# A change to a kernel

A Trainium2 kernel in Tile for eight cores. Each change is traced through the code before it is run; then its result is given, and at the end why.

## The inputs

From the reference program:

~~~python
kernel_name = 'mk_conv_preact_d2_conv_nhwc32_3b29c3'
_drawn_inputs = setup_float32
def setup_float32(seed: int = 0):
    np.random.seed(seed)
    _w = jnp.asarray
    def _rec_inputs():
        import jax
        import jax.numpy as jnp
        _gk = jax.random.key(0)
        x = -7.109e-05 + 0.9999 * jax.random.normal(jax.random.fold_in(_gk, 1), (8, 512, 512, 32), jnp.float32)
        return x
    x = _rec_inputs()
    def _L0_conv_setup():
        import jax, jax.numpy as jnp
        import numpy as np
        B, H, Wd, C = (8, 512, 512, 32)
        MODES = 32
        key = jax.random.key(0)
        k1, k2 = jax.random.split(key)
        x = jax.random.normal(k1, (B, H, Wd, C), dtype=jnp.float32)
        scale = (2.0 / (C + C)) ** 0.5
        W = jax.random.normal(k2, (MODES, MODES, C, C), dtype=jnp.float32) * scale
        return {'x': x, 'W': W}
    _L0_conv_all = _L0_conv_setup()
    _L0_conv_in = {k: v for k, v in _L0_conv_all.items() if k in ('W', )}
    del _L0_conv_all
    def _L1_conv_setup():
        import jax, jax.numpy as jnp
        import numpy as np
        from jax import lax
        K = 5
        PAD = K - 1
        PAD_L = PAD // 2
        PAD_R = PAD - PAD_L
        def _mvcnn_down(inputs, w, b):
            kernel = jnp.transpose(w[:, :, 0, :], (1, 0, 2))
            def conv_row(x):
                return lax.conv_general_dilated(x, kernel, window_strides=(1,), padding=[(PAD_L, PAD_R)], dimension_numbers=('NWC', 'WIO', 'NWC'))
            rows = jnp.transpose(inputs, (1, 0, 2, 3))
            def step(carry, row):
                x = row + carry
                r = jax.nn.relu(conv_row(x) + b)
                return (r, r)
            init = jnp.zeros_like(rows[0])
            _, out_rows = lax.scan(step, init, rows)
            return jnp.transpose(out_rows, (1, 0, 2, 3))
        key = jax.random.key(0)
        k1, k2 = jax.random.split(key)
        B, H, W, C = (16, 256, 256, 32)
        inputs = jax.random.normal(k1, (B, H, W, C), dtype=jnp.float32)
        w = jax.random.normal(k2, (C, K, 1, C), dtype=jnp.float32) * 0.05
        b = jnp.zeros((C,), dtype=jnp.float32)
        return {'inputs': inputs, 'w': w, 'b': b}
    _L1_conv_all = _L1_conv_setup()
    _L1_conv_in = {k: v for k, v in _L1_conv_all.items() if k in ('w', 'b', )}
    del _L1_conv_all
    return {
        "x": x,
        "L0_conv_W": _L0_conv_in["W"],
        "L1_conv_w": _L1_conv_in["w"],
        "L1_conv_b": _L1_conv_in["b"],
    }
def setup_float32(seed=0):
    import zlib
    import numpy as np
    out = dict(_drawn_inputs(seed))
    spreads = {'L1_conv_b': (0.0, 0.1)}
    factors = {}
    for name, (base, spread) in spreads.items():
        noise = np.random.default_rng([zlib.crc32(name.encode()), seed]).standard_normal(out[name].shape)
        drawn = base * np.exp(spread * noise) if base else spread * noise
        out[name] = jnp.asarray(drawn.astype(out[name].dtype))
    for name, factor in factors.items():
        out[name] = (out[name] * factor).astype(out[name].dtype)
    return out
def setup_inputs():
    return {k: jnp.asarray(v).astype(jnp.bfloat16) for k, v in setup_float32(0).items()}
~~~

## The kernel

This version passes the check below.

~~~python
import numpy as np
import ml_dtypes
from concourse import mybir
import concourse.bass as bass
from concourse.libnrt import logical_to_physical_core_id, get_dma_mask_from_physical
BF = mybir.dt.bfloat16
FP = mybir.dt.float32
ALU = mybir.AluOpType
ACTF = mybir.ActivationFunctionType
ET = mybir.EngineType
H = 512
N = 512 * 512
CR = 4
NCH = H // CR
RING = 4
SLOTS = 5
ND = 4
UR = 32
TB = 8
NPRE0, NPRE = 2, 8
DEPTH = 2
EPS = 1e-5
def input_shard_spec():
    return {
        "x": (("core_a", "core_b", "hbm"), None, None, None),
        "L0_conv_W": (("core_a", "core_b", "hbm"), None, None, None),
    }
def _consts():
    b16 = ml_dtypes.bfloat16
    k = np.arange(32)
    t = np.arange(512)
    ang = 2 * np.pi * ((t[:, None] * k[None, :]) % 512) / 512.0
    cos, sin = np.cos(ang), np.sin(ang)
    F = np.stack([cos, -sin], -1).reshape(4, 128, 64).transpose(1, 0, 2)
    Gre = np.stack([cos, -sin], -1)
    Gim = np.stack([sin, cos], -1)
    G = np.stack([Gre, Gim], 1).reshape(4, 128, 2, 64).transpose(1, 0, 2, 3)
    a = np.where(k == 0, 1.0, 2.0) / N
    Rt = np.concatenate([(cos * a).T, (sin * a).T], 0)
    Rt = Rt.reshape(64, 64, 2, 4).transpose(0, 2, 1, 3)
    E = np.stack([cos, -sin], -1).reshape(512, 64).T
    E2 = np.zeros((128, 2, 512))
    E2[:64, 0] = E
    E2[64:, 1] = E
    I = np.eye(128)
    c = np.arange(128) % 32
    D = (c[:, None] == c[None, :]).astype(float)
    A = (c[:, None] // 2 == c[None, :] // 2).astype(np.float32) / (2.0 * N)
    J = np.zeros((128, 64))
    J[2 * k + 1, 2 * k] = -1.0
    J[2 * k, 2 * k + 1] = 1.0
    JE = J[:64] @ E[:, :UR]
    JE = np.concatenate([JE, JE], 0)
    cb = lambda v: np.ascontiguousarray(v.reshape(v.shape[0], -1)).astype(b16)
    keep = np.concatenate([cb(E2), cb(I)], 1)
    return keep, np.concatenate([cb(F), cb(G), cb(D), cb(J), cb(JE)], 1), cb(Rt), A
def kernel(tc, ins, outs):
    nc = tc.nc
    x, W, cw, cbias = ins["x"], ins["L0_conv_W"], ins["L1_conv_w"], ins["L1_conv_b"]
    out = outs[0]
    PE, ACT, DVE, SP, g = nc.tensor, nc.scalar, nc.vector, nc.sync, nc.gpsimd
    ost = nc.alloc_sbuf_tensor("ost", [128, RING, 512], BF)
    rcv = [nc.alloc_sbuf_tensor(f"rcv{i}", [128, 7, 512], BF) for i in range(SLOTS)]
    ready = nc.alloc_semaphore("ready")
    sent = [nc.alloc_semaphore(f"sent{i}") for i in range(RING)]
    arrive = [nc.alloc_semaphore(f"arrive{i}") for i in range(SLOTS)]
    credit = [nc.alloc_semaphore(f"credit{i}") for i in range(SLOTS)]
    csent = nc.alloc_semaphore("csent")
    stored = nc.alloc_semaphore("stored")
    dsem = tc.alloc_semaphore("dsem", fresh=True)
    keep_np, big_np, rt_np, f32_np = _consts()
    keep_d = nc.inline_tensor(keep_np, "ckeep")
    big_d = nc.inline_tensor(big_np, "cbig")
    rt_d = nc.inline_tensor(rt_np, "crt")
    f32_d = nc.inline_tensor(f32_np, "cf32")
    import contextlib
    with contextlib.ExitStack() as st:
        cpool = st.enter_context(tc.sbuf_pool(name="const", bufs=1))
        xpool = st.enter_context(tc.sbuf_pool(name="x", bufs=1))
        keep = cpool.tile([128, keep_np.shape[1]], BF, name="keep")
        E2 = keep[:, 0:1024].rearrange("p (a b) -> p a b", a=2)
        I = keep[:, 1024:1152]
        ones_t = cpool.tile([128, 128], BF, name="ones")
        ones = ones_t[:]
        W3 = cpool.tile([128, 3, 128], BF, name="W3")
        kapD = cpool.tile([128, 128], BF, name="kapD")
        bb = cpool.tile([128, 1], BF, name="bb")
        bf = cpool.tile([128, 1], FP, name="bf")
        sm = [cpool.tile([128, 8], FP, name=f"sm{i}") for i in range(4)]
        sct = cpool.tile([128, 24], FP, name="sct")
        sc = [sct[:, i:i + 1] for i in range(24)]
        S2 = cpool.tile([128, 128], BF, name="S2")
        hib = cpool.tile([128, 1], BF, name="hib")
        uL = [cpool.tile([128, 76], BF, name=f"uL{i}") for i in range(2)]
        uR = [cpool.tile([128, 76], BF, name=f"uR{i}") for i in range(2)]
        epool = st.enter_context(tc.sbuf_pool(name="early", bufs=1))
        xbt = [epool.tile([128, 4096], BF, name="xb0")]
        rrp = st.enter_context(tc.sbuf_pool(name="rr", bufs=2))
        ptmp = tc.sbuf_pool(name="tmpc", bufs=1)
        flat = lambda t: t.rearrange("p a b -> p (a b)")
        wmine = flat(rcv[4][:, 0:2])
        Ysb = flat(rcv[4][0:64, 2:4])
        XB = flat(rcv[3][:, 0:4]).rearrange("p (a b c d) -> p a b c d", a=8, b=32, c=4)
        junk = rcv[3][:, 4]
        Yd = rcv[2][:, 4].rearrange("p (a b c) -> p a b c", a=8, b=32)
        Agg, diag, onesf = [rcv[2][:, i, 0:256].bitcast(FP) for i in range(3)]
        Z = flat(ost[:]).rearrange("p (r k c) -> p r k c", r=2, k=32)
        xt = {}
        xv = x[0].rearrange("(hc h) w c -> hc h (w c)", h=128)
        x0p = [xpool.tile([128, 8192], BF, name=f"x0p{i}") for i in range(2)]
        for wc in range(4):
            xt[0, wc] = x0p[wc // 2][:, (wc % 2) * 4096:(wc % 2) * 4096 + 4096]
            for hc in range(1, 4):
                xt[hc, wc] = xpool.tile([128, 4096], BF, name=f"x{hc}_{wc}")[:]
        tp_ = ptmp.__enter__()
        big = tp_.tile([128, 256], BF, name="big")[:]
        bg2 = flat(rcv[0][:, 0:2])[:, 0:big_np.shape[1] - 256]
        Rt = tp_.tile([64, 2, 64, 4], BF, name="Rt")
        F = big[:, 0:256].rearrange("p (a b) -> p a b", a=4)
        G = bg2[:, 0:512].rearrange("p (a r b) -> p a r b", a=4, r=2)
        D = bg2[:, 512:640]
        J = bg2[:, 640:704]
        JE = bg2[:, 704:704 + UR]
        wq = W3[:].rearrange("p a b -> p (a b)")[:, 0:160]
        M3 = rcv[0][:, 2, 0:384].rearrange("p (a b) -> p a b", a=3)
        short = [flat(rcv[3][:, 5:7]), flat(rcv[1][:, 0:2])]
        def load(wc, hc):
            SP.dma_start(out=xt[hc, wc], in_=xv[hc, :, wc * 4096:(wc + 1) * 4096])
        pW = tc.sbuf_pool(name="pW", bufs=1, side="right")
        Wsb = pW.__enter__().tile([128, 8, 1024], BF, name="Wsb")
        pa = tc.sbuf_pool(name="pa", bufs=1)
        pap = pa.__enter__()
        SP.dma_start(out=big, in_=big_d[:, 0:256])
        def loads(wc):
            for hc in range(4):
                load(wc, hc)
            if wc == 0:
                SP.dma_start(out=bg2, in_=big_d[:, 256:])
                SP.dma_start(out=keep[:], in_=keep_d[:, :])
            if wc == 3:
                SP.dma_start(out=Rt[:].rearrange("p a b c -> p (a b c)"), in_=rt_d[:, :])
        loads(0)
        st.enter_context(tc.manual_schedule(engines={ET.Pool}))
        for k in range(4):
            g.dma_start(out=wq[32 * k:32 * k + 32, :], in_=cw.rearrange("i k o c -> i (k o c)"))
            g.dma_start(out=bb[32 * k:32 * k + 32, :], in_=cbias.rearrange("(c o) -> c o", o=1))
        for k in range(4):
            g.dma_start(out=wmine[32 * k:32 * k + 32, :].rearrange("c (x d) -> c x d", d=32), in_=W[k].rearrange("x c d -> c x d"))
        g.dma_start(out=Agg, in_=f32_d[:, :])
        za = ACT.partition_id() >> 4
        zs = SP.partition_id() >> 4
        pid = SP.partition_id()
        st.enter_context(tc.manual_schedule(engines={ET.PE, ET.Activation, ET.DVE}))
        def grp(name, i):
            e = str(i.ins.engine)
            other = {"EngineType.Activation": "EngineType.DVE", "EngineType.DVE": "EngineType.Activation"}[e]
            tc.declare_no_dep(i.ins, group=name + other, reason="disjoint parts")
            tc.add_to_no_dep_group(name + e, i.ins)
        DVE.memset(ones, 1.0)
        for i in range(4):
            DVE.memset(sm[i][:], 0.0)
        for t in uL + uR:
            DVE.memset(t[:], 0.0)
        eps = sc[23]
        DVE.memset(eps, EPS)
        DVE.memset(flat(rcv[3][:, 0:4]), 0.0)
        def build_m3():
            DVE.memset(M3.rearrange("p a b -> p (a b)"), 0.0)
            DVE.tensor_copy(out=bf[:], in_=bb[:])
            for s in (-1, 0, 1):
                for ri in range(4):
                    for ro in range(4):
                        k = 4 * s + ri - ro + 2
                        if 0 <= k < 5:
                            DVE.tensor_copy(out=M3[32 * ri:32 * ri + 32, s + 1, 32 * ro:32 * ro + 32], in_=wq[32 * ri:32 * ri + 32, 32 * k:32 * k + 32])
        psX = tc.psum_pool(name="psX", bufs=1)
        ppx = psX.__enter__()
        X = ppx.tile([128, 8, 64], FP, name="X")
        SS = ppx.tile([128, 2], FP, name="st")
        psA = tc.psum_pool(name="psA", bufs=1)
        pp = psA.__enter__()
        state = {"ss": True, "x": True}
        def ssmm(s):
            for j in range(8):
                PE.matmul(SS[:, 0:1], lhsT=s[:, j * 128:(j + 1) * 128], rhs=ones[:, 0:1], start=state["ss"], stop=True, skip_group_check=True)
                state["ss"] = False
        uw = pap.tile([128, 1024], BF, name="sq", bufs=4)[:, 0:512]
        DVE.memset(uw, 0.0)
        wt = pp.tile([128, 16, UR], FP, name="xtp")
        for i in range(10):
            PE.matmul(wt[:].rearrange("p a b -> p (a b)"), lhsT=ones, rhs=uw, start=True, stop=True, skip_group_check=True)
        def stage2(wc, Z, mid=None):
            PE.matmul(SS[0:32, 1:2], lhsT=Z[:, 0, 0, :], rhs=ones[:, 0:1], start=False, stop=True, skip_group_check=True)
            for gg in range(8):
                if mid is not None and gg == 6:
                    mid()
                for ri in range(2):
                    PE.matmul(X[:, gg, :], lhsT=Z[:, ri, 4 * gg:4 * gg + 4, :].rearrange("p a b -> p (a b)"), rhs=G[:, wc, ri, :],
                              start=state["x"], stop=True, skip_group_check=True)
                    state["x"] = False
        nvar1, s1, is1, Nm = sc[2:6]
        V1, m1 = sct[:, 0:2], sc[1]
        st1 = None
        def norm1_stats():
            nonlocal st1
            DVE.tensor_copy(out=sm[0][:, 0:1], in_=SS[:, 0:1])
            DVE.tensor_copy(out=sm[0][0:32, 1:2], in_=SS[0:32, 1:2])
            st1 = ppx.tile([128, 2], FP, name="st")
            PE.matmul(st1[:], lhsT=Agg[:], rhs=sm[0][:, 0:2], start=True, stop=True)
        xb0 = xbt[0][:].rearrange("p (r q) -> p r q", q=128)
        def xtr(bk):
            t = pp.tile([128, 16, UR], FP, name="xtp")
            for i in range(16):
                q = 16 * bk + i
                PE.matmul(t[:, i], lhsT=xt[0, q // 32][:, (q % 32) * 128:(q % 32 + 1) * 128], rhs=I[:, 0:UR], start=(i == 0), stop=True, skip_group_check=True)
            return t
        def xte(bk, t):
            ACT.copy(xb0[:, :, 16 * bk:16 * bk + 16].rearrange("p r q -> p q r"), t[:])
        xtsteps = {(1, 1): 0, (1, 2): 1, (1, 3): 2, (2, 1): 3, (2, 2): 4, (2, 3): 5, (3, 1): 6, (3, 2): 7}
        pendz, pends = None, None
        for wc in range(4):
            zt = [pp.tile([128, 8, 64], FP, name="z", bufs=5) for _ in range(4)]
            for hc in range(4):
                def zmm(c0):
                    for c in range(c0, c0 + 8):
                        PE.matmul(zt[c // 8][:, c % 8, :], lhsT=xt[hc, wc][:, c::32], rhs=F[:, hc, :], start=(hc == 0 and c % 8 == 0), stop=True, skip_group_check=True)
                last = wc == 3 and hc == 3
                def sq(qt):
                    s = pap.tile([128, 1024], BF, name="sq", bufs=4)[:] if qt < 2 or last else short[qt - 2]
                    src = xt[hc, wc][:, qt * 1024:(qt + 1) * 1024]
                    if qt == 1 or (qt == 3 and not last):
                        ACT.activation(s, src, ACTF.Square)
                    else:
                        DVE.tensor_tensor(out=s, in0=src, in1=src, op=ALU.mult)
                    return s
                def add(a, b):
                    DVE.tensor_tensor(out=a, in0=a, in1=b, op=ALU.add)
                if wc == 2 and hc == 0:
                    build_m3()
                sqs = [sq(qt) for qt in range(4)]
                if not last:
                    add(sqs[0], sqs[2])
                    add(sqs[1], sqs[3])
                zmm(0)
                zmm(8)
                if hc == 0 and wc < 3:
                    loads(wc + 1)
                if pends:
                    ssmm(pends[0])
                zmm(16)
                if pends:
                    ssmm(pends[1])
                pends = sqs
                zmm(24)
                if (wc, hc) in xtsteps:
                    bk = xtsteps[wc, hc]
                    xte(bk, xtr(bk))
                if last:
                    def evac(b):
                        src = zt[b][:].rearrange("p c (k r) -> p r k c", r=2)
                        dst = Z[:, :, :, 8 * b:8 * b + 8]
                        if b < 3:
                            grp("Zw", ACT.copy(dst, src))
                        else:
                            grp("Zw", DVE.tensor_copy(out=dst, in_=src))
                    for b in range(4):
                        evac(b)
                    ssmm(sqs[0])
                    ssmm(sqs[1])
                    ssmm(sqs[2])
                    ssmm(sqs[3])
                    stage2(wc, Z, norm1_stats)
                else:
                    if pendz is not None and hc == 0:
                        stage2(*pendz)
                        pendz = None
                    if hc == 3:
                        for b in range(4):
                            src = zt[b][:].rearrange("p c (k r) -> p r k c", r=2)
                            dst = Z[:, :, :, 8 * b:8 * b + 8]
                            if b % 2 == 0:
                                ACT.copy(dst, src)
                            else:
                                DVE.tensor_copy(out=dst, in_=src)
                        pendz = (wc, Z)
        with tc.collective(replica_groups=[list(range(8))], shared_outs=[Wsb[:]], sems=1) as cc:
            (recv,) = cc.sems
            g.keepalive_nop([g.lower_ap(xt[3, 3])])
            cc.remote_dma_broadcast_einops(Wsb[:], wmine, remote_sem=recv, repeat="R p f -> S p R f")
            cc.wait_inc(recv, 16, acquire=[Wsb[:]])
        DVE.tensor_copy(out=V1, in_=st1[:])
        DVE.scalar_tensor_tensor(out=nvar1, in0=m1, scalar=m1, in1=V1[:, 0:1], op0=ALU.mult, op1=ALU.subtract)
        ACT.activation(is1, nvar1, ACTF.Sqrt, bias=eps, scale=-1.0)
        DVE.tensor_scalar(out=Nm, in0=m1, scalar1=float(N), scalar2=None, op0=ALU.mult)
        DVE.reciprocal(out=s1, in_=is1)
        psA.__exit__(None, None, None)
        psB = tc.psum_pool(name="psB", bufs=1)
        pp = psB.__enter__()
        def bank():
            return pp.tile([128, 512], FP, name="b", bufs=6)
        def warm(n):
            t = bank()
            for i in range(n):
                PE.matmul(t[:, 0:128], lhsT=ones, rhs=ones, start=True, stop=True, skip_group_check=True)
        warm(24)
        for hf in range(2):
            for j in range(4):
                q = slice(32 * j, 32 * j + 32)
                src = X[q, 4 * hf:4 * hf + 4].rearrange("p g (k r) -> p (g k) r", r=2)
                dst = XB[q, 4 * hf:4 * hf + 4, :, j, :].rearrange("p g k r -> p (g k) r")
                if j % 2 == 0:
                    grp("XBw", DVE.tensor_scalar(out=dst, in0=src, scalar1=s1[q], scalar2=None, op0=ALU.mult))
                else:
                    grp("XBw", ACT.activation(dst, src, ACTF.Copy, scale=s1[q]))
            if hf == 0:
                i_ = DVE.tensor_scalar(out=XB[0:32, 0, 0, 0, 0:1], in0=X[0:32, 0, 0:1], scalar1=Nm[0:32], scalar2=s1[0:32], op0=ALU.subtract, op1=ALU.mult)
                tc.add_to_no_dep_group("XBwEngineType.DVE", i_.ins)
        pa.__exit__(None, None, None)
        pd = tc.sbuf_pool(name="pd", bufs=1)
        pdp = pd.__enter__()
        P = [pdp.tile([64, 8, 64], BF, name=f"P{i}") for i in range(4)]
        U = pdp.tile([64, 32, UR], BF, name="U")
        DVE.memset(onesf, 1.0)
        def extract(t, dst, b, eng, j, gn):
            q = slice(32 * j, 32 * j + 32)
            s = t[q].rearrange("p (g k f e) -> p g k f e", g=2, k=8, f=4)[:, :, :, j, :]
            d = dst[q, :, 16 * b:16 * b + 16].rearrange("p k (g e) -> p g k e", e=8)
            if eng == "A":
                grp(gn, ACT.copy(d, s))
            else:
                grp(gn, DVE.tensor_copy(out=d, in_=s))
        Ydf = Yd.rearrange("p k y r -> p k (y r)")
        for b in range(4):
            t = bank()
            for i in range(2):
                for kg in range(8):
                    gg = 2 * b + i
                    PE.matmul(t[:, i * 256 + kg * 32:i * 256 + kg * 32 + 32], lhsT=Wsb[:, gg, kg * 128:(kg + 1) * 128],
                              rhs=XB[:, gg, 4 * kg:4 * kg + 4].rearrange("p a b c -> p (a b c)"), start=True, stop=True, skip_group_check=True)
            for j in range(4):
                extract(t, Ydf, b, "DADA"[j], j, "Ydw")
        pW.__exit__(None, None, None)
        pdT = tc.sbuf_pool(name="pT", bufs=1, side="right")
        pdTp = pdT.__enter__()
        T = [pdTp.tile([128, 32, 128], BF, name=f"T{i}") for i in range(2)]
        XDp = bank()
        xbv = XB.rearrange("p g (k f) y r -> p k f g (y r)", f=4)
        for j in range(4):
            PE.matmul(XDp[32 * j:32 * j + 32, :], lhsT=D[:, 32 * j:32 * j + 32], rhs=xbv[:, :, j], start=True, stop=True, skip_group_check=True)
        Yp = [bank(), bank()]
        for kg in range(8):
            PE.matmul(Yp[kg // 4][0:64, 128 * (kg % 4):128 * (kg % 4) + 128], lhsT=Yd[:, kg].rearrange("p y r -> p (y r)"), rhs=I, start=True, stop=True, skip_group_check=True)
        Yf = Ysb
        ACT.copy(Yf[:, 0:512], Yp[0][0:64])
        ACT.copy(Yf[:, 512:1024], Yp[1][0:64])
        y2 = Yd.rearrange("p k y r -> p (k y r)")
        xd2 = XDp[:]
        S = sm[1]
        DVE.scalar_tensor_tensor(out=S[0:32, 4:5], in0=y2[0:32, 0:1], scalar=0.5 / N, in1=y2[0:32, 0:1], op0=ALU.mult, op1=ALU.mult)
        DVE.scalar_tensor_tensor(out=S[0:32, 5:6], in0=y2[0:32, 1:2], scalar=-0.5 / N, in1=y2[0:32, 1:2], op0=ALU.mult, op1=ALU.mult)
        DVE.tensor_copy(out=S[0:32, 6:7], in_=y2[0:32, 0:1])
        DVE.scalar_tensor_tensor(out=junk, in0=y2, scalar=2.0 / N, in1=y2, op0=ALU.mult, op1=ALU.mult, accum_out=S[:, 2:3])
        DVE.scalar_tensor_tensor(out=junk[0:32, 0:64], in0=y2[0:32, 0:64], scalar=-1.5 / N, in1=y2[0:32, 0:64], op0=ALU.mult, op1=ALU.mult, accum_out=S[0:32, 3:4])
        DVE.scalar_tensor_tensor(out=junk, in0=xd2, scalar=4.0 / N, in1=y2, op0=ALU.mult, op1=ALU.mult, accum_out=S[:, 0:1])
        DVE.scalar_tensor_tensor(out=junk[0:32, 0:64], in0=xd2[0:32, 0:64], scalar=-2.0 / N, in1=y2[0:32, 0:64], op0=ALU.mult, op1=ALU.mult, accum_out=S[0:32, 1:2])
        warm(16)
        for b in range(2):
            t = bank()
            for i in range(16):
                d = 16 * b + i
                PE.matmul(t[0:32, UR * i:UR * i + UR], lhsT=Yf[:, d::32], rhs=E2[0:64, 0, 0:UR], start=True, stop=True, skip_group_check=True)
                PE.matmul(t[32:64, UR * i:UR * i + UR], lhsT=Yf[:, d::32], rhs=JE[0:64, :], start=True, stop=True, skip_group_check=True)
            ACT.copy(U[:, 16 * b:16 * b + 16].rearrange("p a b -> p (a b)"), t[0:64])
        st2 = ppx.tile([128, 8], FP, name="st")
        PE.matmul(st2[:, 0:7], lhsT=Agg, rhs=S[:, 0:7], start=True, stop=True)
        RtQ = Rt[:].rearrange("k s q r -> k r q s")
        def direct(c):
            cell = {}
            def mm(hh, r):
                if "t" not in cell:
                    cell["t"] = bank()
                PE.matmul(cell["t"][32 * r:32 * r + 32, 128 * hh:128 * hh + 128].rearrange("p (q s) -> p q s", s=2), lhsT=U[:, :, 4 * c + hh],
                          rhs=RtQ[:, r], start=True, stop=True, skip_group_check=True)
            def ev():
                xc = xbt[0][:, 512 * c:512 * c + 512]
                DVE.scalar_tensor_tensor(out=xc, in0=cell["t"][:], scalar=kap, in1=xc, op0=ALU.add, op1=ALU.add)
            return [lambda hh=hh, r=r: mm(hh, r) for hh in range(4) for r in range(4)], ev
        def pstage(b):
            t = bank()
            for i in range(8):
                d = 8 * b + i
                PE.matmul(t[0:32, 64 * i:64 * i + 64], lhsT=Yf[:, d::32], rhs=I[0:64, 0:64], start=True, stop=True, skip_group_check=True)
                PE.matmul(t[32:64, 64 * i:64 * i + 64], lhsT=Yf[:, d::32], rhs=J[0:64, :], start=True, stop=True, skip_group_check=True)
            ACT.copy(P[b][:].rearrange("p a b -> p (a b)"), t[0:64])
        def tstage(hf, b):
            cell = {}
            def mm(i, par):
                if "t" not in cell:
                    cell["t"] = bank()
                PE.matmul(cell["t"][64 * par:64 * par + 64, 128 * i:128 * i + 128], lhsT=P[b // 2][:, (4 * b + i) % 8, :],
                          rhs=Rt[:, par, 32 * hf:32 * hf + 32].rearrange("p a b -> p (a b)"), start=True, stop=True, skip_group_check=True)
            def ev():
                dst = T[hf][:].rearrange("p q (r d) -> p d (q r)", d=32)[:, 4 * b:4 * b + 4]
                ACT.copy(dst, cell["t"][:].rearrange("p (d e) -> p d e", d=4))
            return [lambda i=i, par=par: mm(i, par) for i in range(4) for par in range(2)] + [ev]
        V = sm[2]
        w1, w2, m2, var2, s2, is2, bs, nbs, kap = sc[6:15]
        X_ = mybir.AxisListType.X
        tq = [tstage(hf, b) for hf in range(2) for b in range(8)]
        d0, e0 = direct(0)
        d1, e1 = direct(1)
        DVE.tensor_reduce(out=V[:, 0:1], in_=st2[:, 0:2], axis=X_, op=ALU.add)
        DVE.tensor_reduce(out=V[:, 1:2], in_=st2[:, 2:6], axis=X_, op=ALU.add)
        DVE.tensor_copy(out=V[:, 2:3], in_=st2[:, 6:7])
        DVE.scalar_tensor_tensor(out=w1, in0=V[:, 0:1], scalar=is1, in1=nvar1, op0=ALU.mult, op1=ALU.subtract)
        DVE.scalar_tensor_tensor(out=w2, in0=V[:, 2:3], scalar=V[:, 2:3], in1=V[:, 1:2], op0=ALU.mult, op1=ALU.subtract)
        DVE.tensor_scalar(out=var2, in0=w1, scalar1=w2, scalar2=0.0, op0=ALU.subtract, op1=ALU.max)
        ACT.activation(is2, var2, ACTF.Sqrt, bias=eps)
        pstage(0)
        for f in d0:
            f()
        pstage(1)
        for f in tq[0] + tq[1]:
            f()
        DVE.tensor_tensor(out=m2, in0=m1, in1=V[:, 2:3], op=ALU.add)
        DVE.tensor_scalar(out=diag, in0=I, scalar1=is2, scalar2=None, op0=ALU.mult)
        inv = ppx.tile([128, 128], FP, name="st")
        PE.matmul(inv[:], lhsT=onesf, rhs=diag, start=True, stop=True)
        DVE.reciprocal(out=s2, in_=is2)
        DVE.scalar_tensor_tensor(out=kap, in0=bf[:], scalar=is2, in1=m2, op0=ALU.mult, op1=ALU.subtract)
        DVE.tensor_scalar(out=nbs, in0=bf[:], scalar1=is2, scalar2=-1.0, op0=ALU.mult, op1=ALU.mult)
        e0()
        DVE.tensor_tensor(out=bs, in0=bf[:], in1=is2, op=ALU.mult)
        xrow0 = xbt[0][:, 0:128]
        for t, q0, o in ((uL[0], 0, 1), (uR[0], 56, 2)):
            ACT.activation(t[:, o:o + 72], xrow0[:, q0:q0 + 72], ACTF.Identity, bias=nbs)
        DVE.scalar_tensor_tensor(out=W3[:], in0=M3, scalar=s2, in1=inv[:].unsqueeze(1).to_broadcast([128, 3, 128]), op0=ALU.mult, op1=ALU.mult)
        vv = sm[3]
        DVE.tensor_scalar(out=hib[:], in0=kap, scalar1=-1.0, scalar2=None, op0=ALU.mult)
        DVE.tensor_copy(out=vv[0:32, 0:1], in_=hib[0:32])
        DVE.scalar_tensor_tensor(out=vv[32:64, 0:1], in0=kap[32:64], scalar=-1.0, in1=hib[32:64], op0=ALU.mult, op1=ALU.subtract)
        DVE.tensor_scalar(out=kapD[:], in0=D, scalar1=vv[:, 0:1], scalar2=None, op0=ALU.mult)
        pstage(2)
        pstage(3)
        for f in d1:
            f()
        e1()
        DVE.tensor_scalar(out=S2[:], in0=I, scalar1=s2, scalar2=None, op0=ALU.mult)
        for b in range(NPRE0, NPRE):
            for f in tq[b]:
                f()
        def mask_for(s, d):
            m = get_dma_mask_from_physical(s, d)
            bits = [i for i in range(16) if m >> i & 1]
            k = (s * 4) % len(bits)
            return sum(1 << b for b in (bits + bits)[k:k + ND])
        with tc.tile_critical(name="comm", done={(dsem, 1): [ost[:]] + [t[:] for t in rcv]}) as section:
            g.sem_inc(dsem, 1)
            for arm in g.switch_core_id(n=128):
                rank = arm.logical % 8
                chip0 = arm.logical - rank
                def credit_out(slot):
                    for r in range(1, 8):
                        d = logical_to_physical_core_id(chip0 + r)
                        m = get_dma_mask_from_physical(arm.pa.phys, d)
                        g.remote_sem_update(remote_sem=credit[slot], local_sem=csent, pid=d % 8, routing_id=arm.pa.rid, dma_engine_mask=m & -m)
                if rank == 0:
                    for k in range(SLOTS):
                        credit_out(k)
                    for k in range(NCH - SLOTS):
                        g.wait_ge(stored, k + 1)
                        credit_out(k % SLOTS)
                    g.wait_ge(csent, NCH * 7)
                else:
                    d = logical_to_physical_core_id(chip0)
                    m = mask_for(arm.pa.phys, d)
                    for k in range(NCH):
                        g.wait_ge(ready, k + 1)
                        g.wait_ge(credit[k % SLOTS], k // SLOTS + 1)
                        g.remote_dma(rcv[k % SLOTS][:, rank - 1, :], ost[:, k % RING, :], remote_sem=arrive[k % SLOTS], local_sem=sent[k % RING],
                                     pid=d % 8, routing_id=arm.pa.rid, dma_engine_mask=m)
                    for i in range(RING):
                        g.wait_ge(sent[i], ((NCH - 1 - i) // RING + 1) * ND)
        rrs = {}
        prbank = None
        def xstore(row):
            if row < 128:
                return xbt[row // 32 % 2][:].rearrange("p (r q) -> p r q", q=128), row % 32
            return x0p[row // 64 % 2][:].rearrange("p (r q) -> p r q", q=128), row % 64
        def xchunk(k):
            t, r = xstore(4 * k)
            return t[:, r:r + 4].rearrange("p r q -> p (r q)")
        def xrow(h, q0, q1):
            t, r = xstore(h)
            return t[:, r, q0:q1]
        def produce(row0, nr):
            nw = 512 // nr
            hc, ho = row0 // 128, row0 % 128
            fs = []
            for q0 in range(0, 128, nw):
                cell = {}
                def mm(kind, i, q0=q0, cell=cell):
                    def f():
                        if "t" not in cell:
                            cell["t"] = bank()[:].rearrange("p (w h) -> p w h", w=nw)
                        q = q0 + i
                        if kind == 0:
                            PE.matmul(cell["t"][:, i], lhsT=xt[hc, q // 32][:, (q % 32) * 128:(q % 32 + 1) * 128],
                                      rhs=I[:, ho:ho + nr], start=(i == 0), stop=True, skip_group_check=True)
                        else:
                            PE.matmul(cell["t"][:, i], lhsT=T[q // 64][:, (q % 64) // 2, :], rhs=E2[:, q % 2, row0:row0 + nr], start=False, stop=True, skip_group_check=True)
                    return f
                def ev(q0=q0, cell=cell):
                    t, r = xstore(row0)
                    ACT.activation(t[:, r:r + nr, q0:q0 + nw].rearrange("p r q -> p q r"), cell["t"], ACTF.Identity, bias=kap)
                fs += [mm(0, i) for i in range(nw)] + [mm(1, i) for i in range(nw)] + [ev]
            return fs
        obs = {}
        def out_early(k):
            fs = []
            def kap_mm(a):
                if a == 0:
                    obs[k] = psC.tile([128, 4, 128], FP, name="ob", bufs=2)
                PE.matmul(obs[k][:, a], lhsT=ones, rhs=kapD[:], start=(a == 0), stop=True, skip_group_check=True)
            def x_mm(a):
                PE.matmul(obs[k][:, a], lhsT=xchunk(k)[:, a::4], rhs=I, start=False, stop=True, skip_group_check=True)
            for a in range(4):
                fs += [lambda a=a: kap_mm(a), lambda a=a: x_mm(a)]
            return fs
        def out_late(k):
            def r_mm(a):
                PE.matmul(obs[k][:, a], lhsT=rrs[k][:, a::4], rhs=S2[:], start=False, stop=True, skip_group_check=True)
            def ev():
                if k >= RING:
                    ACT.wait_ge(sent[k % RING], za + (k // RING) * ND)
                i_ = ACT.copy(ost[:, k % RING, :], obs[k][:].rearrange("p a b -> p (a b)"))
                tc.declare_no_dep(i_.ins, section, reason="slot semaphores order the ring")
                tc.add_to_no_dep_group("ostw", i_.ins)
                n_ = ACT.keepalive_nop([ACT.lower_ap(ost[:, k % RING, :])])
                tc.declare_no_dep(n_.ins, section, reason="slot semaphores order the ring")
                ACT.sem_inc(ready, 1)
            return [lambda a=a: r_mm(a) for a in range(4)] + [ev]
        units = [(r, 32) for r in range(32, 128, 32)] + [(r, 64) for r in range(128, 512, 64)]
        span = [(13, 30), (34, 62), (66, 94), (97, 126)] + [(r + (2 if r > 128 else 0), r + 62) for r in range(128, 448, 64)]
        psB.__exit__(None, None, None)
        psX.__exit__(None, None, None)
        psC = st.enter_context(tc.psum_pool(name="psC", bufs=1))
        bank = lambda: psC.tile([128, 512], FP, name="pr", bufs=2)
        first = []
        for b in range(NPRE, 16):
            first += tq[b]
            if (b - NPRE) % 2 == 1 and (b - NPRE) // 2 < 6:
                d_, e_ = direct(2 + (b - NPRE) // 2)
                first += d_ + [e_]
        work, earlyq, lateq, ui = first, [], [], 0
        wend = 11
        def pace(q, slots):
            m = -(-len(q) // max(1, slots))
            for f in q[:m]:
                f()
            del q[:m]
        def fill(part, h):
            hh = h % CR
            if lateq and h <= 2 * CR:
                pace(lateq, 2 - part)
            elif lateq and 2 * hh + part >= 3:
                pace(lateq, 2 * (2 - hh) + 2 - part)
            if earlyq:
                pace(earlyq, 2 * (3 - hh) + 2 - part)
            if work:
                pace(work, 2 * (wend - h) + 2 - part)
        for h in range(H):
            j, k, hh = h % TB, h // CR, h % CR
            n = 4 * (-(-(71 - j) // 4))
            cu, nx = h % 2, (h + 1) % 2
            if hh == 0:
                earlyq += out_early(k)
                psL = psC.tile([128, CR, 80], FP, name="psL", bufs=2)
                psR = psC.tile([128, CR, 80], FP, name="psR", bufs=2)
            if ui < len(units) and span[ui][0] == h:
                assert not work
                if ui == 0:
                    pd.__exit__(None, None, None)
                    ptmp.__exit__(None, None, None)
                    xbt.append(st.enter_context(tc.sbuf_pool(name="xb", bufs=1)).tile([128, 4096], BF, name="xb1"))
                work, wend = produce(*units[ui]), span[ui][1]
                ui += 1
            def step(dst, src, w0, w1):
                DVE.scalar_tensor_tensor(out=dst, in0=src, scalar=nbs, in1=xrow(h + 1, 4 * w0, 4 * w1), op0=ALU.max, op1=ALU.add)
            for s in range(3):
                PE.matmul(psL[:, hh, 8:8 + n], lhsT=W3[:, s], rhs=uL[cu][:, s:s + n], start=(s == 0), stop=(s == 2), skip_group_check=True)
            if h + 1 < H:
                step(uL[nx][:, 1:1 + n], psL[:, hh, 8:8 + n], 0, n // 4)
            fill(0, h)
            for s in range(3):
                PE.matmul(psR[:, hh, 72 - n:72], lhsT=W3[:, s], rhs=uR[cu][:, 73 - n + s:73 + s], start=(s == 0), stop=(s == 2), skip_group_check=True)
            if h + 1 < H:
                if j == TB - 1:
                    step(uL[nx][:, 65:73], psR[:, hh, 8:16], 16, 18)
                    step(uR[nx][:, 2:10], psL[:, hh, 64:72], 14, 16)
                step(uR[nx][:, 74 - n:74], psR[:, hh, 72 - n:72], 32 - n // 4, 32)
            if hh == CR - 1:
                rrs[k] = rrp.tile([128, 512], BF, name="rr")
                for half, src in ((0, psL), (1, psR)):
                    ACT.activation(rrs[k][:].rearrange("p (h q) -> p h q", h=4)[:, :, 64 * half:64 * half + 64], src[:, :, 8:72], ACTF.Relu, bias=bs)
            fill(1, h)
            if hh == CR - 1:
                assert not lateq and not earlyq
                lateq += out_late(k)
        for f in lateq:
            f()
        for case in tc.Switch({ET.SP: pid != 0}, 2):
            if case == 0:
                with tc.manual_schedule(engines={ET.SP}):
                    dmas = {}
                    def fin(k):
                        n = SP.keepalive_nop([SP.lower_ap(rcv[k % SLOTS][:])])
                        for d in dmas[k]:
                            tc.add_manual_dep(n.ins, d.ins.name, mybir.DependencyInfo(mybir.DependencyClass.Sync, mybir.DependencyReason.DATA), reason="stored")
                        SP.sem_inc(stored, 1)
                        SP.sem_inc(sent[k % RING], ND)
                    for k in range(NCH):
                        SP.wait_ge(ready, zs + (k + 1))
                        d0 = SP.dma_start(out=out[0, k * CR:k * CR + CR].flatten().rearrange("(p f) -> p f", p=128), in_=ost[:, k % RING, :])
                        tc.declare_no_dep(d0.ins, group="ostw", reason="slot semaphores order the ring")
                        SP.wait_ge(arrive[k % SLOTS], zs + (k // SLOTS + 1) * ND * 7)
                        d = SP.dma_start(out=out[1:8, k * CR:k * CR + CR].rearrange("b h w c -> b (h w c)").rearrange("b (p f) -> p b f", p=128), in_=rcv[k % SLOTS][:])
                        dmas[k] = (d0, d)
                        if k >= DEPTH:
                            fin(k - DEPTH)
                    for k in range(NCH - DEPTH, NCH):
                        fin(k)
        pdT.__exit__(None, None, None)
~~~

## The check

Each version is built for the chip and then run in the instruction-level simulator with its race detector on. The run must end, and the outputs must be finite and agree with the reference within bounds. A version can fail by a data race, a semaphore race, a deadlock, NaN or inf, wrong values, a read of memory that it has not written, or a refusal by the build. The simulator fills memory that was never written with NaN and refuses most reads of bytes that still belong to an earlier tile. Tile gives a tile its slot at its first write; tiles of one tag take their slots in the order in which the code first writes them, while other ready work may be reordered; a deadlock over slots is found when the kernel is built. The race detector takes semaphore waits and drains, with what follows from them, as order. Queue order serves between TensorE's matmuls and transposes, except in the row-tile case below; on another engine it does not order a compute instruction's write after an earlier compute instruction's read, whatever the distance. It also counts as data races, when nothing orders them, two engines on one PSUM bank and 32-partition quadrant, reads included; two matmuls from different row tiles of one tiling mode into one bank and quadrant; and two Pool instructions in which different Q7 cores both read or both write the same 16 partitions, the cores being counted from each operand's start partition. A wait on an engine's compute instruction covers its earlier compute instructions. Most reads of SBUF or PSUM bytes last written under another tensor's name are refused, padding included.

## Change 1, to the kernel above

~~~diff
--- before.py
+++ after.py
@@ -17,7 +17,6 @@
 ND = 4
 UR = 32
 TB = 8
-NPRE0, NPRE = 2, 8
 DEPTH = 2
 EPS = 1e-5
 def input_shard_spec():
@@ -99,7 +98,6 @@
         ptmp = tc.sbuf_pool(name="tmpc", bufs=1)
         flat = lambda t: t.rearrange("p a b -> p (a b)")
         wmine = flat(rcv[4][:, 0:2])
-        Ysb = flat(rcv[4][0:64, 2:4])
         XB = flat(rcv[3][:, 0:4]).rearrange("p (a b c d) -> p a b c d", a=8, b=32, c=4)
         junk = rcv[3][:, 4]
         Yd = rcv[2][:, 4].rearrange("p (a b c) -> p a b c", a=8, b=32)
@@ -302,6 +300,10 @@
             t = bank()
             for i in range(n):
                 PE.matmul(t[:, 0:128], lhsT=ones, rhs=ones, start=True, stop=True, skip_group_check=True)
+        def hot(n):
+            t = bank()
+            for i in range(n):
+                PE.matmul(t[:], lhsT=ones, rhs=keep[:, 0:512], start=True, stop=True, skip_group_check=True)
         warm(24)
         for hf in range(2):
             for j in range(4):
@@ -320,6 +322,9 @@
         pdp = pd.__enter__()
         P = [pdp.tile([64, 8, 64], BF, name=f"P{i}") for i in range(4)]
         U = pdp.tile([64, 32, UR], BF, name="U")
+        Ysb = pdp.tile([64, 1024], BF, name="Ysb")[:]
+        Jt = pdp.tile([64, 64], BF, name="Jt")
+        DVE.tensor_copy(out=Jt[:], in_=J[0:64, :])
         DVE.memset(onesf, 1.0)
         def extract(t, dst, b, eng, j, gn):
             q = slice(32 * j, 32 * j + 32)
@@ -363,7 +368,7 @@
         DVE.scalar_tensor_tensor(out=junk[0:32, 0:64], in0=y2[0:32, 0:64], scalar=-1.5 / N, in1=y2[0:32, 0:64], op0=ALU.mult, op1=ALU.mult, accum_out=S[0:32, 3:4])
         DVE.scalar_tensor_tensor(out=junk, in0=xd2, scalar=4.0 / N, in1=y2, op0=ALU.mult, op1=ALU.mult, accum_out=S[:, 0:1])
         DVE.scalar_tensor_tensor(out=junk[0:32, 0:64], in0=xd2[0:32, 0:64], scalar=-2.0 / N, in1=y2[0:32, 0:64], op0=ALU.mult, op1=ALU.mult, accum_out=S[0:32, 1:2])
-        warm(16)
+        hot(4)
         for b in range(2):
             t = bank()
             for i in range(16):
@@ -374,24 +379,37 @@
         st2 = ppx.tile([128, 8], FP, name="st")
         PE.matmul(st2[:, 0:7], lhsT=Agg, rhs=S[:, 0:7], start=True, stop=True)
         RtQ = Rt[:].rearrange("k s q r -> k r q s")
-        def direct(c):
+        def direct(c, eng="D"):
             cell = {}
+            xc = xbt[0][:, 512 * c:512 * c + 512]
             def mm(hh, r):
                 if "t" not in cell:
                     cell["t"] = bank()
+                    if eng == "A":
+                        i_ = PE.matmul(cell["t"][:], lhsT=I, rhs=xc, start=True, stop=True, skip_group_check=True)
+                        for e in ("Activation", "DVE"):
+                            tc.declare_no_dep(i_.ins, group="xbwEngineType." + e, reason="disjoint parts")
                 PE.matmul(cell["t"][32 * r:32 * r + 32, 128 * hh:128 * hh + 128].rearrange("p (q s) -> p q s", s=2), lhsT=U[:, :, 4 * c + hh],
-                          rhs=RtQ[:, r], start=True, stop=True, skip_group_check=True)
+                          rhs=RtQ[:, r], start=(eng == "D"), stop=True, skip_group_check=True)
             def ev():
-                xc = xbt[0][:, 512 * c:512 * c + 512]
-                DVE.scalar_tensor_tensor(out=xc, in0=cell["t"][:], scalar=kap, in1=xc, op0=ALU.add, op1=ALU.add)
+                if eng == "A":
+                    grp("xbw", ACT.activation(xc, cell["t"][:], ACTF.Identity, bias=kap))
+                else:
+                    i_ = DVE.scalar_tensor_tensor(out=xc, in0=cell["t"][:], scalar=kap, in1=xc, op0=ALU.add, op1=ALU.add)
+                    if c < 4:
+                        grp("xbw", i_)
             return [lambda hh=hh, r=r: mm(hh, r) for hh in range(4) for r in range(4)], ev
         def pstage(b):
-            t = bank()
-            for i in range(8):
+            cell = {}
+            def mm(i, part):
+                if "t" not in cell:
+                    cell["t"] = bank()
                 d = 8 * b + i
-                PE.matmul(t[0:32, 64 * i:64 * i + 64], lhsT=Yf[:, d::32], rhs=I[0:64, 0:64], start=True, stop=True, skip_group_check=True)
-                PE.matmul(t[32:64, 64 * i:64 * i + 64], lhsT=Yf[:, d::32], rhs=J[0:64, :], start=True, stop=True, skip_group_check=True)
-            ACT.copy(P[b][:].rearrange("p a b -> p (a b)"), t[0:64])
+                PE.matmul(cell["t"][32 * part:32 * part + 32, 64 * i:64 * i + 64], lhsT=Yf[:, d::32], rhs=(I[0:64, 0:64], Jt[:])[part],
+                          start=True, stop=True, skip_group_check=True)
+            def ev():
+                ACT.copy(P[b][:].rearrange("p a b -> p (a b)"), cell["t"][0:64])
+            return [lambda i=i, part=part: mm(i, part) for i in range(8) for part in range(2)] + [ev]
         def tstage(hf, b):
             cell = {}
             def mm(i, par):
@@ -406,9 +424,12 @@
         V = sm[2]
         w1, w2, m2, var2, s2, is2, bs, nbs, kap = sc[6:15]
         X_ = mybir.AxisListType.X
-        tq = [tstage(hf, b) for hf in range(2) for b in range(8)]
-        d0, e0 = direct(0)
-        d1, e1 = direct(1)
+        dq = [direct(c, "DADADDDD"[c]) for c in range(8)]
+        def run(fs):
+            for f in fs:
+                f()
+        for c in range(4):
+            run(dq[c][0])
         DVE.tensor_reduce(out=V[:, 0:1], in_=st2[:, 0:2], axis=X_, op=ALU.add)
         DVE.tensor_reduce(out=V[:, 1:2], in_=st2[:, 2:6], axis=X_, op=ALU.add)
         DVE.tensor_copy(out=V[:, 2:3], in_=st2[:, 6:7])
@@ -416,12 +437,6 @@
         DVE.scalar_tensor_tensor(out=w2, in0=V[:, 2:3], scalar=V[:, 2:3], in1=V[:, 1:2], op0=ALU.mult, op1=ALU.subtract)
         DVE.tensor_scalar(out=var2, in0=w1, scalar1=w2, scalar2=0.0, op0=ALU.subtract, op1=ALU.max)
         ACT.activation(is2, var2, ACTF.Sqrt, bias=eps)
-        pstage(0)
-        for f in d0:
-            f()
-        pstage(1)
-        for f in tq[0] + tq[1]:
-            f()
         DVE.tensor_tensor(out=m2, in0=m1, in1=V[:, 2:3], op=ALU.add)
         DVE.tensor_scalar(out=diag, in0=I, scalar1=is2, scalar2=None, op0=ALU.mult)
         inv = ppx.tile([128, 128], FP, name="st")
@@ -429,7 +444,8 @@
         DVE.reciprocal(out=s2, in_=is2)
         DVE.scalar_tensor_tensor(out=kap, in0=bf[:], scalar=is2, in1=m2, op0=ALU.mult, op1=ALU.subtract)
         DVE.tensor_scalar(out=nbs, in0=bf[:], scalar1=is2, scalar2=-1.0, op0=ALU.mult, op1=ALU.mult)
-        e0()
+        dq[0][1]()
+        dq[1][1]()
         DVE.tensor_tensor(out=bs, in0=bf[:], in1=is2, op=ALU.mult)
         xrow0 = xbt[0][:, 0:128]
         for t, q0, o in ((uL[0], 0, 1), (uR[0], 56, 2)):
@@ -440,15 +456,10 @@
         DVE.tensor_copy(out=vv[0:32, 0:1], in_=hib[0:32])
         DVE.scalar_tensor_tensor(out=vv[32:64, 0:1], in0=kap[32:64], scalar=-1.0, in1=hib[32:64], op0=ALU.mult, op1=ALU.subtract)
         DVE.tensor_scalar(out=kapD[:], in0=D, scalar1=vv[:, 0:1], scalar2=None, op0=ALU.mult)
-        pstage(2)
-        pstage(3)
-        for f in d1:
-            f()
-        e1()
+        dq[2][1]()
+        dq[3][1]()
+        hot(4)
         DVE.tensor_scalar(out=S2[:], in0=I, scalar1=s2, scalar2=None, op0=ALU.mult)
-        for b in range(NPRE0, NPRE):
-            for f in tq[b]:
-                f()
         def mask_for(s, d):
             m = get_dma_mask_from_physical(s, d)
             bits = [i for i in range(16) if m >> i & 1]
@@ -541,19 +552,21 @@
                 ACT.sem_inc(ready, 1)
             return [lambda a=a: r_mm(a) for a in range(4)] + [ev]
         units = [(r, 32) for r in range(32, 128, 32)] + [(r, 64) for r in range(128, 512, 64)]
-        span = [(13, 30), (34, 62), (66, 94), (97, 126)] + [(r + (2 if r > 128 else 0), r + 62) for r in range(128, 448, 64)]
+        span = [(14, 30), (34, 62), (66, 94), (97, 126)] + [(r + (2 if r > 128 else 0), r + 62) for r in range(128, 448, 64)]
         psB.__exit__(None, None, None)
         psX.__exit__(None, None, None)
         psC = st.enter_context(tc.psum_pool(name="psC", bufs=1))
         bank = lambda: psC.tile([128, 512], FP, name="pr", bufs=2)
         first = []
-        for b in range(NPRE, 16):
-            first += tq[b]
-            if (b - NPRE) % 2 == 1 and (b - NPRE) // 2 < 6:
-                d_, e_ = direct(2 + (b - NPRE) // 2)
-                first += d_ + [e_]
+        for b in range(8):
+            if b % 2 == 0:
+                first += pstage(b // 2)
+            for hf in range(2):
+                first += tstage(hf, b)
+            if b % 2 == 0:
+                first += dq[4 + b // 2][0] + [dq[4 + b // 2][1]]
         work, earlyq, lateq, ui = first, [], [], 0
-        wend = 11
+        wend = 13
         def pace(q, slots):
             m = -(-len(q) // max(1, slots))
             for f in q[:m]:
@@ -561,6 +574,8 @@
             del q[:m]
         def fill(part, h):
             hh = h % CR
+            if h < 3:
+                hot(1)
             if lateq and h <= 2 * CR:
                 pace(lateq, 2 - part)
             elif lateq and 2 * hh + part >= 3:
~~~

### Trace

1. Hunks in order.
 - Constants: `NPRE0, NPRE` go.
 - `Ysb` leaves `rcv[4]`.
 - `hot(n)` is new: one `bank()` tile, n full-width matmuls reading `keep[:, 0:512]`.
 - `Ysb` and `Jt` become tiles of pool `pd`; DVE copies `J` into `Jt`.
 - `warm(16)` becomes `hot(4)`.
 - `direct` gains an "A" form, with an identity matmul into PSUM, `start=False` sums and an ACT evacuation, plus the "xbw" no-dep groups.
 - `pstage` becomes a step list.
 - `dq` holds eight directs. The first four matmul groups run before the V reductions; their evacuations follow `nbs` and `kapD`.
 - Early pstage/tstage work leaves the prologue.
 - `span[0]` starts at 14, `wend` is 13, `first` is rebuilt, and `fill` issues `hot(1)` for h < 3.

2. Do any removed names survive? `NPRE0` and `NPRE` were used only in the two removed loops. `tq`, `d0`, `e0`, `d1`, `e1` are gone with their users; the SP section defines its own `d0`. `hot` closes over `bank` in the same function scope, so in the row loop it takes the "pr" tag of `psC`. Names resolve.

3. Why does `Ysb` move, and does anything deferred still read `rcv`? The `comm` section hands `ost` and `rcv` to remote writes. `pstage` now runs after it, reading `Yf` (in `pd`), `I` (in `keep`) and `Jt` (in `pd`). `tstage` reads `P` and `Rt`; `direct` reads `U`, `Rt`, `I` and `xbt[0]`. The other `rcv` aliases, `JE`, `D`, `M3`, `diag`, `onesf`, `Agg` and `Yd` among them, are all last used in lines emitted before the section. `Jt` is filled from `bg2`, which one DMA loads and nothing overwrites by then (`M3` is in row 2 of `rcv[0]`, `bg2` in rows 0 and 1). Both new tiles are written before their first read.

4. Space, since SBUF is nearly full. Bytes per partition:
 - `ost` 4096 + `rcv` 35840 = 39936.
 - const, small tiles padded to 32 bytes: 2304+256+768+256+32+32+128+96+256+32+640 = 4800, making 44736.
 - `xb0` 8192 makes 52928; `rr` 2048 makes 54976.
 - x: 32768 + 98304 makes 186048.
 - tmpc 512 + 1024 makes 187584.
 - While `pa` is open: +8192 and `Wsb` 16384, total 212160.
 - `pd` is now 4096 + 2048 + 2048 + 128 = 8320; with `Wsb` still open, 212288.

 The Trainium skill's SBUF page gives about 208 KiB usable. That leaves about 500 bytes; the peak rises by 128. Later `xb1` needs 8192 of the 9856 freed by `pd` and `ptmp`. It fits by this count, with little to spare.

5. Prologue PSUM. `psX` has X and "st", two banks; `psB` has six. Four directs are live together (dq0 to dq3). Earlier holders XDp, Yp, the hot tile and the two U tiles are read by DVE or ACT, or only written by PE, without needing any direct. So dq0 to dq3 get slots. `inv` follows them on PE and waits for `diag`, which waits for `is2` from ACT; ACT's dq1 evacuation comes later than `is2` and waits for `kap` on DVE. `kap` needs `is2` and `m2`, not a direct. No cycle.

6. Values of the "A" direct. The identity matmul has `lhsT=I`, K = M = 128, `rhs=xc` of 512 columns: one bank, bf16 operands. With `start=True` it clears the bank's bits in all four quadrants and sets every column. The sixteen `start=False` matmuls write quadrant r, columns 128·hh to 128·hh+127, each once, so they add. Columns run as row hh, position 2q+s, the same order as `xc`. ACT Identity with `bias=kap` gives x + direct + kap, as the DVE form does. The "D" form keeps `start=True`; each start clears bits in its quadrant but no data, and each column is written once.

7. Row tiles: do K=128 and K=64 matmuls into one bank race? Both start at row 0, so no second row position of one tiling mode is involved. The skill's TensorE page has matmuls complete in program order, and the check exempts only different row tiles. The sum is ordered.

8. Do the no-dep groups drop a real dependency? PE's reads of `xc` 1 and 3 ignore the group's ACT and DVE writes. For c=1 the writer of the same bytes is the ACT evacuation, which also reads the bank that later PE matmuls of the same direct wrote. Waiting for those covers the earlier identity matmul. The c=0 and c=2 DVE writes touch other 512-column slices. The original `xte` writers are outside the group, so PE still waits for them. The `kap` writer is outside it, as are the `xrow0` readers after ev0. Only disjoint pairs, or one already ordered through PSUM, lose an edge.

9. Loop queue. `first` has 4·17 + 16·9 + 4·17 = 280 steps. At h=0, part 0, slots = 28, so m = 10; then 270/27, 260/26, and so on, always 10. At h=13, part 1, one slot remains and takes the rest. `assert not work` at h=14 holds, and `pd` and `ptmp` close with all users issued. P[b//2] precedes both b's that use it.

10. "pr" has two slots: can `hot(1)` jam it? P0 is steps 0–16, T(0,0) 17–25, T(1,0) 26–34, dq4 35–51. Fills take 0–9, 10–19, 20–29, 30–39, 40–49, 50–59, each preceded by a hot. dq4 is open across both the fifth and sixth hots. Were slots strictly alternated, the sixth hot would need dq4's slot, whose last steps come later on PE: a deadlock. The scheduler allocates from a free pool, however, and the fifth hot's tile has only its own PE matmul as accessor, so its slot is free. The sixth takes it. All other moments have one open work cell and one hot. "ob", psL and psR use their own tags, so two banks each make eight.

11. Are rows ready in time? dq0–dq3 cover rows 0–15 before the loop. dq4–dq7 cover rows 16–31 and finish by h=13; row 16 is first read by `step` at h=15. Unit 0 (rows 32–63) runs h=14 to 30, and row 32 is read at h=31. T is complete at h=13, before the first `produce`. `hot` reads `keep`, loaded long before, and its output is discarded.

12. Weighing: no certain fault appears. The remaining risks are the roughly 500 bytes of step 4 and the sixth hot tile of step 10. The riskiest new access is the PE read of `xc` with dropped dependencies, closed by `ACT.activation(xc, cell["t"][:], ...)` reading the bank that the same direct's later matmuls wrote. The forecast is a pass.

Verdict before the run: it passes the check (chance of passing: 82 in 100).

### Result

The version passed the check.

## Why change 1 passed

A near version failed with a data race:

~~~text
concourse.bass_interp.WorkerRaceCondition: Worker process crashed during simulation: 1 (exit code 1)
Worker 1 raised bass_rust.RaceCondition: Multi-core race on rcv0: prior op issued by core 0, current op issued by core 2 (detected on core 0)
WRITE(rcv0) without proper synchronization with prior op READ(rcv0) which is core 0 PE instruction #3087, but this WRITE is only synchronized with core 0 PE instructions through #2451.
[cut]
~~~

From that version to this one:

~~~diff
--- before.py
+++ after.py
@@ -99,5 +99,4 @@
         flat = lambda t: t.rearrange("p a b -> p (a b)")
         wmine = flat(rcv[4][:, 0:2])
-        Ysb = flat(rcv[4][0:64, 2:4])
         XB = flat(rcv[3][:, 0:4]).rearrange("p (a b c d) -> p a b c d", a=8, b=32, c=4)
         junk = rcv[3][:, 4]
@@ -324,4 +323,7 @@
         P = [pdp.tile([64, 8, 64], BF, name=f"P{i}") for i in range(4)]
         U = pdp.tile([64, 32, UR], BF, name="U")
+        Ysb = pdp.tile([64, 1024], BF, name="Ysb")[:]
+        Jt = pdp.tile([64, 64], BF, name="Jt")
+        DVE.tensor_copy(out=Jt[:], in_=J[0:64, :])
         DVE.memset(onesf, 1.0)
         def extract(t, dst, b, eng, j, gn):
@@ -404,5 +406,5 @@
                     cell["t"] = bank()
                 d = 8 * b + i
-                PE.matmul(cell["t"][32 * part:32 * part + 32, 64 * i:64 * i + 64], lhsT=Yf[:, d::32], rhs=(I[0:64, 0:64], J[0:64, :])[part],
+                PE.matmul(cell["t"][32 * part:32 * part + 32, 64 * i:64 * i + 64], lhsT=Yf[:, d::32], rhs=(I[0:64, 0:64], Jt[:])[part],
                           start=True, stop=True, skip_group_check=True)
             def ev():
~~~

The place most easily broken is the deferral of `pstage`. Its matmuls now run from `first` inside the row loop, after the section named `comm`. That section lists `ost` and all `rcv` buffers in `done={(dsem, 1): ...}`, so reads of `rcv` emitted earlier are ordered before it. Its first action is `g.sem_inc(dsem, 1)`, and rank 0 then calls `credit_out(k)` for every slot, which lets the other cores write `rcv`. A core 0 read emitted later is not covered by these first credits.

In the near version the deferred matmul still took `J[0:64, :]`, and `J` is a view of `rcv[0]`. The message reports a write of `rcv0` issued by core 2 against a `rcv0` read, core 0 PE instruction #3087, with order only through #2451. The pair is a `J` matmul and the peer's `g.remote_dma`: of the views of `rcv[0]`, PE reads only `J` after the section, and only that line lets a peer write `rcv`. The message itself numbers the PE instruction and gives only the issuing core of the write. `Ysb` in `rcv[4]` had the same exposure, which the printed message does not show.

Here `Jt` and `Ysb` are tiles of `pd`, and `DVE.tensor_copy(out=Jt[:], in_=J[0:64, :])` reads `rcv[0]` before the section. In the first kernel all four `pstage` calls preceded the section, which protected the same operands. The rule comes from the code and the message.

The trace in hindsight. The forecast was right. Step 3 decided it: it asked what deferred work still reads `rcv`, and found `Yf` and `Jt` in `pd` and every other alias last used before the section. It did not spell out that the credits open the buffers; the near run shows that part.



The pass settles the roughly 500 bytes of step 4 and the sixth hot tile of step 10: the build found room and no slot cycle. Step 10 leaned on the free-pool description and step 8 on how a no-dep group treats a non-member, which the printed code does not show. Neither is shown on a chip: not run.

To carry over. When work is moved past the point where a core grants peers credit to write a buffer, list every operand of the moved work, constants included, and check whether any is a view of that buffer.
